# A change to a kernel

A Trainium2 kernel in raw Bass. Each change is traced through the code before it is run; then its result is given, and at the end why.

## The inputs

The reference program's inputs, by name, type and shape:

~~~text
x: float32 [64, 64, 512]
itok_B_0_7: int32 [64]
L0_cond_Wg: float32 [512, 2048]
L0_cond_Wu: float32 [512, 2048]
L0_cond_Wd: float32 [2048, 512]
L0_cond_Ag: float32 [8, 512, 16]
L0_cond_Bg: float32 [8, 16, 2048]
L0_cond_Au: float32 [8, 512, 16]
L0_cond_Bu: float32 [8, 16, 2048]
L0_cond_Ad: float32 [8, 2048, 16]
L0_cond_Bd: float32 [8, 16, 512]
L1_cond_weights: float32 [8, 64, 64]
~~~

## The kernel

This version passes the check below. Parts that the changes do not touch are left out, as marked.

~~~python
from contextlib import ExitStack
import concourse.bass as bass
from concourse import mybir
F32 = mybir.dt.float32
F32R = mybir.dt.float32r
I32 = mybir.dt.int32
ALU = mybir.AluOpType
ACT = mybir.ActivationFunctionType
P = 128
BATCH, SEQ, D, I = 64, 64, 512, 2048
ADAPTERS, RANK = 8, 16
CH = I // P
KT = D // P
GROUPS, GT, HALF = 4, 1024, 512
STEPS = GROUPS * CH
SLOTS = GT // SEQ
QUADS, QS = 4, 4
QT, QR = QS * SEQ, QS * RANK
LATE_T = 5
BLK = 2 * HALF
WB = 2 * P
PIECE = 2
PIECES = CH // PIECE
BC = 2 * WB
GATHER = SLOTS * 16
PAIRS, KC = 16, CH // 2
PPG = PAIRS // GROUPS
HD = D // 2
TR = 2 * RANK
WHI, AHI, WLO, ALO = 0, HD, HD + TR, 2 * HD + TR
WIDE, SLIM = 2 * HD + 2 * TR, 2 * HD
# ... lines 32 to 38 stand in the diff
WD_ORDER = (WDT1, WD11, WDT2, WDN4, WD21, WDT3, WD22)
AD_SLOTS = (WD11, WDT1, WDN4, WD21)
AD_SLOT_AFTER = ((4, 5, 6, 6), (1, 2, 4, 5))
KIB4 = 4096
def cond_resid_kernel(nc, x, xg, idx, packed, wd, a_gu, b_gu, a_d, b_d, w1, slot_mask, tok_mask, eye, out):
    ctx = ExitStack()
    with ctx:
        def sem(name):
            return ctx.enter_context(nc.semaphore(name))
        slab = ctx.enter_context(nc.sbuf_tensor("slab", [P, 53208], F32))
        base = nc.sbuf_base - 53208 * 4
        def at(name, offset, shape, dt=F32):
            return nc.alloc_sbuf_tensor_at(name, shape, dt, offset=base + offset)
        xst = [at(f"xst{k}", k * KIB4, [P, BLK]) for k in range(8)]
        xo_hi = [at(f"xo_hi{k}", 32768 + k * 8192, [P, BLK], F32R) for k in range(7)]
        xo_lo = [at(f"xo_lo{k}", 32768 + k * 8192 + KIB4, [P, BLK], F32R) for k in range(7)]
        raw = [at(f"raw{i}", 90112 + i * KIB4, [P, 4 * WB]) for i in range(2)]
        wsum = at("wsum", 98304, [P, 4 * WB])
        w_hi = [at(f"w_hi{i}", 102400 + i * 14336, [P, 7 * WB], F32R) for i in range(2)]
        w_lo = [at(f"w_lo{i}", 102400 + i * 14336 + 7168, [P, 7 * WB], F32R) for i in range(2)]
        p1_s = at("p1_s", 131072, [P, HALF])
        p5_s = at("p5_s", 133120, [P, HALF])
        u2_s = at("u2_s", 135168, [P, HALF])
        v22 = at("v22", 137216, [P, HALF])
# ... lines 63 to 69 stand in the diff
        t_f = at("t_f", 202752, [P, QT])
        b_raw = at("b_raw", 188416, [P, PIECE, WB])
        b_hl = at("b_hl", 190464, [P, PIECE, BC], F32R)
        hs1, hs2, hs3 = [at(f"hs{i + 1}", 204800 + i * 2048, [P, HALF]) for i in range(3)]
# ... lines 74 to 78 left out
        smask = at("smask", 211200, [P, QS])
# ... lines 80 to 105 left out
        ps = [ctx.enter_context(nc.psum_tensor(f"ps{i}", [P, 2 * D], F32)) for i in range(4)]
        RA = [ps[0][:, 0:D], ps[2][:, 0:D]]
        RB = [ps[0][:, D:2 * D], ps[2][:, D:2 * D]]
        RC = [ps[1][:, 0:D], ps[3][:, 0:D]]
        RD = ps[3][:, D:2 * D]
        RT = ps[1][:, D:2 * D]
        T_BANKS = [RT, RA[1], RB[1], RC[1]]
        h_dram = nc.dram_tensor("h_dram", (PAIRS, PRODUCTS, P, KC, P), F32, kind="Internal").ap()
        wd_dram = nc.dram_tensor("wd_dram", (2, P, KC, HD), F32, kind="Internal").ap()
# ... lines 115 to 121 stand in the diff
        bq0_hi_done, bq0_lo_done = sem("bq0_hi_done"), sem("bq0_lo_done")
        bq_in = [sem(f"bq_in{i}") for i in range(4)]
# ... lines 124 to 134 stand in the diff
        p1_kept, p5_kept, u2_kept = sem("p1_kept"), sem("p5_kept"), sem("u2_kept")
        c11_done, u3_done, v22_done, c12_done = sem("c11_done"), sem("u3_done"), sem("v22_done"), sem("c12_done")
        silu1_done, silu2_done = sem("silu1_done"), sem("silu2_done")
        h1_done, h2_done = sem("h1_done"), sem("h2_done")
# ... lines 139 to 177 left out
        def x_turn(g, k):
            return 7 * g + X_ORDER[g].index(XOPS[k])
        def piece_of(g, k):
            return PIECES - 1 - k if g % 2 else k
        def chunk_of(s):
            g, c = divmod(s, CH)
# ... lines 184 to 186 left out
        def load_no(s):
            return s - PIECE * (s // CH)
        block = ctx.enter_context(nc.Block())
        @block.sync
# ... lines 191 to 199 stand in the diff
                for k in range(4):
                    sp.dma_start(xst[k][:, :], xg[g, :, k]).then_inc(x_in[k], 16)
            def store_op(s, op, tile, col):
                g, k = s // CH, chunk_of(s) // 2
                sp.dma_start(h_dram[PPG * g:PPG * (g + 1), op, :, k, :].rearrange("q p t -> p q t"),
                             tile[:, col:col + HALF].rearrange("p (q t) -> p q t", q=PPG)).then_inc(h_stored[op], 16)
            def store_even(s):
                sp.wait_ge(h1_done, s + 1)
                store_op(s, H11, h_f[0], 0)
            def store_odd(s):
                sp.wait_ge(h2_done, s + 1)
                store_op(s, H22, h_f[1], HALF)
                sp.wait_ge(h1_done, s + 1)
# ... lines 213 to 234 left out
            def load_wd11():
                sp.wait_ge(x_lo_done, 7 * GROUPS)
                load_parts(WD11, WLO, wd[0])
            def load_wd12():
                sp.wait_ge(x_lo_done, 7 * GROUPS)
                sp.wait_ge(t_lo_done, 2 * QUADS * GROUPS)
# ... lines 241 to 245 left out
            def load_wd21_early():
                sp.wait_ge(x_lo_done, 7 * GROUPS)
# ... lines 248 to 370 left out
                sp.wait_ge(y_done[j], p + 1)
                sp.dma_start(out[p, :, j], xs[p % 3][:, j, :]).then_inc(y_last_stored, 16)
            sp.wait_ge(y_last_stored, 32)
# ... lines 374 to 385 stand in the diff
                pool.dma_start(b_raw[:, :, :], b_gu[(i + 1) % PIECES].rearrange("a r k c -> (a r) k c")).then_inc(b_in, 16)
            def b_lo(i):
                pool.wait_ge(b_hi_done, i + 1)
                pool.tensor_tensor(b_hl[:, :, WB:2 * WB], b_raw[:, :, :], b_hl[:, :, 0:WB].bitcast(F32), ALU.subtract)\
                    .then_inc(b_lo_done, 1)
            def store_b(i):
# ... lines 392 to 402 stand in the diff
                               tile[:, col:col + HALF].rearrange("p (q t) -> p q t", q=PPG)).then_inc(h_stored[op], 16)
            def store_s3(n):
                pool.wait_ge(hs3_done, n + 1)
# ... lines 406 to 446 left out
            def load_mix(p):
# ... lines 448 to 452 left out
                for b in range(QS):
                    a = number(pool, seq_of(p, b))
                    r = SEQ * (b % 2)
                    for part, tile in enumerate((mix_hi, mix_lo)):
                        pool.dma_start(tile[p % 2][r:r + SEQ, b // 2, r:r + SEQ].bitcast(F32),
                                       w1_dram[part, bass.ds(a, 1)].rearrange("a c d -> (a c) d")).then_inc(mix_in[p % 2], 16)
            def store_y(p):
                for j in range(2):
# ... lines 461 to 478 stand in the diff
                if s < PIECES:
                    b_lo(s)
                    store_b(s)
# ... lines 482 to 488 stand in the diff
                    store_tables()
                if s % 2:
# ... lines 491 to 508 left out
        @block.scalar
        def _(act):
# ... lines 511 to 517 stand in the diff
            def hi(dst, src):
                return act.activation(dst, src, ACT.Copy)
            def x_hi(g, k):
# ... lines 521 to 530 stand in the diff
                hi(xo_hi[k][:, :], xst[src][:, :]).then_inc(x_hi_done, 1)
            def w_hi_raw(s):
                act.wait_ge(w_in[s % 2], 16 * (load_no(s) // 2 + 1))
# ... lines 534 to 543 stand in the diff
                    act.wait_ge(b_stored, 16 * i)
                hi(b_hl[:, :, 0:WB], b_raw[:, :, :]).then_inc(b_hi_done, 1)
            def bq0_hi(pair):
                q = slice(2 * pair, 2 * pair + 2)
                act.wait_ge(bq_raw_in[pair], 16 * SLOTS // 2)
                hi(bq[0][:, q, :, 0:WB], bq_raw[:, q, :, :]).then_inc(bq0_hi_done, 1)
            def t_hi(g, q):
                i = g * QUADS + q
                act.wait_ge(t_masked, i + 1)
                if g == 1 and q == 0:
                    act.wait_ge(b_stored, 16 * PIECES)
                if g == GROUPS - 1 and q == 0:
                    act.wait_ge(tab_stored, 16 * 5)
                cols = slice(q * QT, (q + 1) * QT)
                hi(t_st[0][g % 2][0:QR, cols], t_f[0:QR, :]).then_inc(t_hi_done, 1)
# ... lines 559 to 576 stand in the diff
                act.activation(p1_s[:, :], p1_s[:, :], ACT.Silu).then_inc(silu1_done, 1)
            def silu_2(s):
                act.wait_ge(c12_done, s + 1)
                act.activation(u2_s[:, :], u2_s[:, :], ACT.Silu).then_inc(silu2_done, 1)
            def table_hi():
                act.wait_ge(tab_in, 32)
                hi(tab_bd_hi[:, :], tab_bd[:, :]).then_inc(tab_hi_done, 1)
                hi(tab_w1_hi[:, :], tab_w1[:, :]).then_inc(tab_hi_done, 1)
            def wd_hi(op):
# ... lines 586 to 589 left out
                elif op == WDT2:
                    act.wait_ge(t2_done, 4)
                    act.wait_ge(p5_done, STEPS)
# ... lines 593 to 599 left out
            def h_hi(n):
# ... lines 601 to 607 left out
                hi(hh[n % 3][:, :, :], h_raw[n % 4][:, :, :]).then_inc(h_hi_done, 1)
            def ad_hi(p, part):
                op = AD_SLOTS[part]
                if part == 0:
                    act.wait_ge(ad_in, 16 * QS * (p + 1))
                if p == 0:
                    act.wait_ge(wd_hi_done, WD_ORDER.index(op) + 1)
# ... lines 615 to 620 left out
                for w in wd_hl[op]:
                    n = w.shape[1]
                    if op == WDN4:
                        src = ad_diff[:, k:k + n, :].rearrange("p k (s r) -> p k s r", s=2)
                    else:
                        src = ad_raw[:, 2 * j:2 * j + 2, e, k:k + n, :].rearrange("p s k r -> p k s r")
# ... lines 627 to 629 left out
            def td_hi(p, j):
# ... lines 631 to 633 left out
                src = td_m[:, j, :].rearrange("p (s r) -> p s r", s=2)
                hi(td_hl[:, j, :, 0, :], src)
                hi(td_hl[:, j, :, 2, :], src).then_inc(td_hi_done[j], 1)
            def td_turn(p, j):
# ... lines 638 to 642 left out
                ra, rb, rc, rd = banks(p)
                hi(td_t[0:3 * TR, j, :], (rb, rd)[j][0:3 * TR, 3 * P:4 * P]).then_inc(td_t_done[j], 1)
# ... lines 645 to 651 stand in the diff
            def x1_split_hi(p, j):
                if j == 0:
# ... lines 654 to 660 left out
                if p == 0:
                    act.wait_ge(wd_lo_done, WD_ORDER.index(WDT2) + 1)
                hi(x1_hi[:, j, :], xs[p % 3][:, j, :]).then_inc(x1_hi_done[j], 1)
# ... lines 664 to 691 stand in the diff
            hi(eye_r[:, :], eye_f[:, :])
            for s in range(1, STEPS - 1):
                g, c = divmod(s, CH)
                first, last = c == 0 and g > 0, c == CH - 1 and g + 1 < GROUPS
# ... lines 696 to 698 left out
                if more:
                    w_hi_raw(s + 1)
# ... lines 701 to 716 left out
                late = LATE_T if g == 0 else 0
# ... lines 718 to 778 left out
        def _(dve):
            def lo(dst, src, hi):
                return dve.tensor_tensor(dst, src, hi.bitcast(F32), ALU.subtract)
            def x_add(g, k, half):
                dst, a, b, op = ((T3, B22, B12, ALU.subtract), (T1, B12, B11, ALU.subtract),
                                 (T2, B22, T1, ALU.subtract), (NT4, B21, T2, ALU.subtract))[k]
                for src in (a, b):
                    if src < 4:
                        dve.wait_ge(x_in[src], 16 * (g + 1))
                    else:
                        dve.wait_ge(x_added[src], g + 1)
                cols = slice(0, BLK) if half is None else slice(half * HALF, (half + 1) * HALF)
                m = dve.tensor_tensor(xst[dst][:, cols], xst[a][:, cols], xst[b][:, cols], op)
                if half != 0:
                    m.then_inc(x_added[dst], 1)
            def x_lo(g, k):
                dve.wait_ge(x_hi_done, x_turn(g, k) + 1)
                lo(xo_lo[k][:, :], xst[XOPS[k]][:, :], xo_hi[k][:, :]).then_inc(x_lo_done, 1)
            def w_add(s, k):
                r = raw[s % 2]
                c = [r[:, i * WB:(i + 1) * WB] for i in range(4)]
                w = [wsum[:, i * WB:(i + 1) * WB] for i in range(4)]
# ... lines 801 to 820 stand in the diff
                lo(w_lo[s % 2][:, b:b + 2 * WB], wsum[:, a:a + 2 * WB], w_hi[s % 2][:, b:b + 2 * WB])\
                    .then_inc(w_lo_done, 1)
            def t_mask(g, q):
                i = g * QUADS + q
                dve.wait_ge(t_done, i + 1)
                if i:
                    dve.wait_ge(t_lo_done, 2 * i)
                bank = T_BANKS[q] if g == 0 else RT
                dve.tensor_tensor(t_f[:, :].rearrange("p (b t) -> p b t", t=SEQ),
                                  bank[:, 0:QT].rearrange("p (b t) -> p b t", t=SEQ),
                                  smask[:, :].unsqueeze(2).to_broadcast([P, QS, SEQ]), ALU.mult).then_inc(t_masked, 1)
            def t_lo(g, q):
                i = g * QUADS + q
                cols = slice(q * QT, (q + 1) * QT)
                gate, up = t_st[0][g % 2], t_st[1][g % 2]
                dve.wait_ge(t_hi_done, 2 * i + 1)
                lo(gate[QR:P, cols], t_f[0:QR, :], gate[0:QR, cols]).then_inc(t_lo_done, 1)
                dve.wait_ge(t_hi_done, 2 * i + 2)
# ... lines 839 to 859 stand in the diff
                    dve.wait_ge(bq0_lo_done, 2)
                elif s % 2:
# ... lines 862 to 867 left out
                dve.wait_ge(v22_done, s + 1)
                dve.tensor_tensor(h_f[s % 2][:, HALF:GT], u2_s[:, :], v22[:, :], ALU.mult).then_inc(h2_done, 1)
            def make_h1(s):
# ... lines 871 to 875 left out
                dve.tensor_tensor(h_f[s % 2][:, 0:HALF], RA[s % 2], p1_s[:, :], ALU.mult).then_inc(h1_done, 1)
            def make_s3(n):
                dve.wait_ge(h1_done, 2 * n + 1)
                dve.wait_ge(h2_done, 2 * n + 1)
                if n:
                    dve.wait_ge(h_stored[HS3], 16 * n)
                dve.tensor_tensor(hs3[:, :], h_f[0][:, 0:HALF], h_f[0][:, HALF:GT], ALU.subtract).then_inc(hs3_done, 1)
            def make_s1(n):
                dve.wait_ge(h2_done, 2 * n + 2)
                if n:
                    dve.wait_ge(h_stored[HS1], 16 * n)
                dve.tensor_tensor(hs1[:, :], h_f[0][:, HALF:GT], h_f[1][:, HALF:GT], ALU.add).then_inc(hs1_done, 1)
            def make_s2(n):
# ... lines 889 to 891 left out
                dve.tensor_tensor(hs2[:, :], hs1[:, :], h_f[0][:, 0:HALF], ALU.subtract).then_inc(hs2_done, 1)
            def make_s4(n):
                dve.wait_ge(hs2_done, n + 1)
                dve.wait_ge(h1_done, 2 * n + 2)
                dve.wait_ge(h_stored[HS2], 16 * (n + 1))
                dve.tensor_tensor(hs2[:, :], h_f[1][:, 0:HALF], hs2[:, :], ALU.subtract).then_inc(hs4_done, 1)
            def table_lo():
                dve.wait_ge(tab_hi_done, 2)
                dve.tensor_tensor(tab_bd[:, :], tab_bd[:, :], tab_bd_hi[:, :].bitcast(F32), ALU.subtract).then_inc(tab_lo_done, 1)
                dve.tensor_tensor(tab_w1[:, :], tab_w1[:, :], tab_w1_hi[:, :].bitcast(F32), ALU.subtract).then_inc(tab_lo_done, 1)
# ... lines 902 to 904 left out
            def wd_t1(m):
# ... lines 906 to 908 left out
                dve.tensor_tensor(out_t1, quarter(WDT1, m, 0), quarter(WD11, m, WLO), ALU.subtract).then_inc(t1_done, 1)
# ... lines 910 to 947 left out
            def ad_lo(p, part):
# ... lines 949 to 952 left out
                for w in wd_hl[op]:
                    n = w.shape[1]
                    if op == WDN4:
                        src = ad_diff[:, k:k + n, :].rearrange("p k (s r) -> p k s r", s=2)
                    else:
                        src = ad_raw[:, 2 * j:2 * j + 2, e, k:k + n, :].rearrange("p s k r -> p k s r")
# ... lines 959 to 1019 left out
            def x1_split_lo(p, j):
                dve.wait_ge(x1_hi_done[j], p + 1)
                lo(x1_lo[:, j, :], xs[p % 3][:, j, :], x1_hi[:, j, :]).then_inc(x1_lo_done[j], 1)
            def make_y(p, j):
                dve.wait_ge(mixed[j], p + 1)
                ra, rb, rc, rd = banks(p)
                dve.tensor_tensor(xs[p % 3][:, j, :], (rb, rd)[j], xs[p % 3][:, j, :], ALU.add).then_inc(y_done[j], 1)
# ... lines 1027 to 1064 stand in the diff
                more = fresh(s + 1)
                make_h2(s - 1)
                make_h1(s - 1)
# ... lines 1068 to 1088 left out
                late = LATE_T if g == 0 else 0
# ... lines 1090 to 1209 left out
        def _(pe):
            def prod(bank, s, w, k, start):
                a = w * WB
                for kk in range(2):
                    wc, xc = slice(a + kk * P, a + (kk + 1) * P), slice(kk * HALF, (kk + 1) * HALF)
                    st = w_hi[s % 2][:, wc], w_lo[s % 2][:, wc]
                    mv = xo_hi[k][:, xc], xo_lo[k][:, xc]
                    pe.matmul(bank, st[0], mv[0], start=start and kk == 0, stop=False, skip_group_check=True)
                    pe.matmul(bank, st[0], mv[1], start=False, stop=False, skip_group_check=True)
                    m = pe.matmul(bank, st[1], mv[0], start=False, stop=kk == 1, skip_group_check=True)
                return m
            def lora(bank, s, u, pair, start):
                g, c = divmod(s, CH)
                b = bq[(s // PIECE) % 2]
                for part in range(2):
                    for i in range(2):
                        q = pair * 2 + i
                        a = part * WB + u * P
                        m = pe.matmul(bank[:, i * QT:(i + 1) * QT], b[:, q, c % PIECE, a:a + P],
                                      t_st[u][g % 2][:, q * QT:(q + 1) * QT], start=start and part == i == 0,
                                      stop=part == i == 1, skip_group_check=True)
# ... lines 1231 to 1237 stand in the diff
                bank = T_BANKS[q] if g == 0 else RT
                if g:
                    pe.wait_ge(t_masked, i if q else 1)
                a = aq[q if g == 0 else 0]
                n = slice((q % 2) * QT, (q % 2 + 1) * QT)
                for k in range(KT):
                    src = xst[(B11, B12, B21, B22)[2 * (k // 2) + q // 2]][:, (k % 2) * HALF:(k % 2 + 1) * HALF]
# ... lines 1245 to 1302 stand in the diff
                if s % PIECE == 0:
                    n = s // PIECE
                    pe.wait_ge(bq_in[n % 4], GATHER * (n // 4 + (n % 4 > 0)))
                if new:
# ... lines 1307 to 1313 stand in the diff
                if s >= 2:
                    pe.wait_ge(c11_done, s - 1)
                if new:
# ... lines 1317 to 1333 stand in the diff
                lora(RA[par], s, 1, 0, False).then_inc(p4_done, 1)
                late = LATE_T if g == 0 else 0
                if 4 <= c - late < 8 and g + 1 < GROUPS:
                    lora_a(g + 1, c - late - 4)
# ... lines 1338 to 1342 left out
            def down(n, k, start):
                p, i = divmod(n, PRODUCTS)
                ra, rb, rc, rd = banks(p)
                bank = {H11: ra, HS1: rc, H22: rd, HS2: ra, H12: rb, HS3: ra, HS4: rc}[i]
# ... lines 1347 to 1352 left out
            def turn(p, j):
                pe.wait_ge(td_lo_done[j], p + 1)
                ra, rb, rc, rd = banks(p)
                pe.matmul((rb, rd)[j][0:3 * TR, 3 * P:4 * P], td_hl[:, j, :, :, :].rearrange("p s e r -> p (s e r)"),
                          eye_r[:, :], start=False, stop=False, skip_group_check=True).then_inc(td_turned[j], 1)
            def lora_down(p, j, half, bank):
                pe.wait_ge(td_t_done[j], p + 1)
                pe.wait_ge(bd_in[p % 2], 16 * QS * (p // 2 + 1))
                return pe.matmul(bank[:, 0:HD], td_t[0:3 * TR, j, :], bd_m[p % 2][0:3 * TR, j, half * HD:(half + 1) * HD],
                                 start=False, stop=True, skip_group_check=True)
            def mix_tile(p, j):
                pe.wait_ge(mix_in[p % 2], 16 * 2 * QS * (p // 2 + 1))
                pe.wait_ge(x1_lo_done[j], p + 1)
                ra, rb, rc, rd = banks(p)
                bank = (rb, rd)[j]
                pe.matmul(bank, mix_hi[p % 2][:, j, :], x1_hi[:, j, :], start=True, stop=False)
                pe.matmul(bank, mix_lo[p % 2][:, j, :], x1_hi[:, j, :], start=False, stop=False)
                pe.matmul(bank, mix_hi[p % 2][:, j, :], x1_lo[:, j, :], start=False, stop=True).then_inc(mixed[j], 1)
# ... lines 1371 to 1373 left out
            for n in range(PAIRS * PRODUCTS):
                p, i = divmod(n, PRODUCTS)
                ra, rb, rc, rd = banks(p)
                if n == 0:
                    pe.wait_ge(h1_done, STEPS - 1)
                    pe.wait_ge(c11_done, STEPS - 1)
                    pe.wait_ge(c12_done, STEPS - 1)
                if n == PRODUCTS:
                    pe.wait_ge(h1_done, STEPS)
                    pe.wait_ge(c11_done, STEPS)
                    pe.wait_ge(c12_done, STEPS)
                    pe.wait_ge(v22_done, STEPS)
# ... lines 1386 to 1389 left out
                if p == 0:
                    pe.wait_ge(wd_lo_done, WD_ORDER.index(i) + 1)
                if i in AD_SLOTS:
                    pe.wait_ge(ad_lo_done, 4 * p + AD_SLOTS.index(i) + 1)
# ... lines 1394 to 1421 left out
def kernel(x, itok_B_0_7, L0_cond_Wg, L0_cond_Wu, L0_cond_Wd, L0_cond_Ag, L0_cond_Bg, L0_cond_Au,
# ... lines 1423 to 1431 left out
    def lora_a(a, n):
        return np.asarray(a).reshape(ADAPTERS, n, P, RANK).transpose(2, 0, 1, 3)
    def by_chunk(b):
        return np.asarray(b).reshape(ADAPTERS, RANK, PIECES, PIECE, P)
    arrays = {
        "x": ar(xf.reshape(GROUPS, 2, PPG, P, D).transpose(0, 2, 3, 1, 4).reshape(PAIRS, P, 2, D)),
        "xg": ar(xf.reshape(GROUPS, 2, HALF, 2, 2, P).transpose(0, 5, 3, 1, 4, 2).reshape(GROUPS, P, 4, BLK)),
        "idx": ar(np.asarray(itok_B_0_7).reshape(1, BATCH)),
        "packed": ar(np.concatenate([quarter(L0_cond_Wg, 0), quarter(L0_cond_Wg, 1), quarter(L0_cond_Wu, 1),
# ... lines 1441 to 1447 stand in the diff
                  .reshape(ADAPTERS, P, CH * RANK)),
        "b_d": ar(np.asarray(L0_cond_Bd).reshape(P, D)),
        "w1": ar(np.asarray(L1_cond_weights).reshape(P, 2 * P)),
        "slot_mask": (np.arange(P)[:, None] % QS == np.arange(QS)[None, :]).astype(np.float32),
        "tok_mask": (np.arange(P)[:, None] // SEQ == np.arange(TR)[None, :] // RANK).astype(np.float32),
# ... lines 1453 to 1462 left out
~~~

## The check

Each version is built for the chip and then run in the instruction-level simulator with its race detector on. The run must end, and the outputs must be finite and agree with the reference within bounds. A version can fail by a data race, a semaphore race, a deadlock, NaN or inf, wrong values, a read of memory that it has not written, or a refusal by the build. The simulator fills memory that was never written with NaN and refuses most reads of bytes that still belong to an earlier tile.

## Change 1, to the kernel above

~~~diff
--- before.py
+++ after.py
@@ -32,7 +32,7 @@
 B11, B12, B21, B22, T1, T2, T3, NT4 = range(8)
 A11, A12, A22, S1, S2, S3, S4 = range(7)
 XOPS = (B11, T1, T2, B21, T3, B22, NT4)
-X_ORDER = [(B11, B21, T1, T2, T3, B22, NT4)] + [XOPS] * (GROUPS - 1)
+X_ORDER = [(B11, B21, B22, T1, T2, T3, NT4)] + [XOPS] * (GROUPS - 1)
 PRODUCTS = 7
 H11, HS1, H22, HS2, H12, HS3, HS4 = range(PRODUCTS)
 WD11, WDT1, WDN4, WDT2, WD21, WDT3, WD22 = range(PRODUCTS)
@@ -63,7 +63,8 @@
         h_f = [at(f"h_f{i}", 139264 + i * KIB4, [P, GT]) for i in range(2)]
         bq = [at(f"bq{i}", 147456 + i * 16384, [P, QUADS, PIECE, BC], F32R) for i in range(2)]
         t_st = [[at(f"t_st{u}{i}", 180224 + i * 8192 + u * KIB4, [P, GT], F32R) for i in range(2)] for u in range(2)]
-        a_all = at("a_all", 196608, [P, ADAPTERS, KT * 2, RANK])
+        a_raw = [at("a_raw", 196608, [P, QS, KT * 2, RANK])] + [at(f"a_raw_first{q}", 131072 + q * 2048, [P, QS, KT * 2, RANK])
+                                                              for q in range(QUADS)]
         aq = [at("aq", 200704, [P, KT * 2, RANK, QS])] + [at(f"aq{q}", 202752 + q * 2048, [P, KT * 2, RANK, QS])
                                                         for q in range(1, QUADS)]
         bq_raw = at("bq_raw", 139264, [P, QUADS, PIECE, WB])
@@ -115,7 +116,8 @@
         bd_dram = nc.dram_tensor("bd_dram", (ADAPTERS, 3, RANK, D), F32, kind="Internal").ap()
         w1_dram = nc.dram_tensor("w1_dram", (2, ADAPTERS, SEQ, SEQ), F32, kind="Internal").ap()
         b_dram = nc.dram_tensor("b_dram", (PIECES, ADAPTERS, RANK, PIECE * BC), F32, kind="Internal").ap()
-        idx_in, a_in, const_in = sem("idx_in"), sem("a_in"), sem("const_in")
+        idx_in, const_in = sem("idx_in"), sem("const_in")
+        a_in = [sem(f"a_in{q}") for q in range(QUADS)]
         x_in = [sem(f"x_in{k}") for k in range(4)]
         w_in = [sem(f"w_in{i}") for i in range(2)]
         b_in, b_stored, bq_raw_in = sem("b_in"), sem("b_stored"), [sem(f"bq_raw_in{i}") for i in range(2)]
@@ -124,11 +126,11 @@
         h_stored = [sem(f"h_stored{i}") for i in range(PRODUCTS)]
         hs1_done, hs2_done, hs3_done, hs4_done = sem("hs1_done"), sem("hs2_done"), sem("hs3_done"), sem("hs4_done")
         x_added = {k: sem(f"x_added_{n}") for k, n in ((T1, "t1"), (T2, "t2"), (T3, "t3"), (NT4, "nt4"))}
-        t3_first = sem("t3_first")
+        b12_hi_done, b12_lo_done = sem("b12_hi_done"), sem("b12_lo_done")
         x_hi_done, x_lo_done = sem("x_hi_done"), sem("x_lo_done")
         w_added, w_hi_done, w_lo_done = sem("w_added"), sem("w_hi_done"), sem("w_lo_done")
         b_hi_done, b_lo_done = sem("b_hi_done"), sem("b_lo_done")
-        a_gathered, t_done, t_masked = sem("a_gathered"), sem("t_done"), sem("t_masked")
+        a_ordered, t_done, t_masked = sem("a_ordered"), sem("t_done"), sem("t_masked")
         t_hi_done, t_lo_done = sem("t_hi_done"), sem("t_lo_done")
         p1_done, p2_done, p3_done, p4_done = sem("p1_done"), sem("p2_done"), sem("p3_done"), sem("p4_done")
         p5_done, p6_done, p7_done, l22_done = sem("p5_done"), sem("p6_done"), sem("p7_done"), sem("l22_done")
@@ -191,9 +193,11 @@
         def _(sp):
             def load_w(s):
                 n = load_no(s)
-                if n >= 2:
+                if n == 2:
+                    sp.wait_ge(w_lo_done, 3)
+                if n >= 3:
                     sp.wait_ge(w_lo_done, 3 * (n - 2) + 1)
-                    sp.wait_ge(w_added, 4 * (n - 1))
+                    sp.wait_ge(w_added, 4 * (n - 2))
                 sp.dma_start(raw[s % 2][:, :], packed[chunk_of(s)]).then_inc(w_in[s % 2], 16)
             def load_x(g):
                 sp.wait_ge(x_lo_done, 7 * g)
@@ -374,12 +378,14 @@
         @block.gpsimd
         def _(pool):
             def gather_a(g, q):
-                if g:
-                    pool.wait_ge(t_done, g * QUADS + q)
                 for s in range(QS):
                     a = number(pool, g * SLOTS + q * QS + s)
-                    pool.tensor_copy(aq[q if g == 0 else 0][:, :, :, s], a_all[:, bass.ds(a, 1), :, :].rearrange("p a k r -> p (a k) r"))\
-                        .then_inc(a_gathered, 1)
+                    pool.dma_start(a_raw[0 if g else q + 1][:, s, :, :].rearrange("p k r -> p (k r)"),
+                                   a_gu[bass.ds(a, 1)].rearrange("a p c -> (a p) c")).then_inc(a_in[q], 16)
+            def order_a(g, q):
+                pool.wait_ge(a_in[q], 16 * QS * (g + 1))
+                pool.wait_ge(t_done, g * QUADS + q)
+                pool.tensor_copy(aq[0][:, :, :, :], a_raw[0][:, :, :, :].rearrange("p s k r -> p k r s")).then_inc(a_ordered, 1)
             def load_b(i):
                 if i:
                     pool.wait_ge(b_lo_done, i)
@@ -392,11 +398,6 @@
                 pool.wait_ge(b_lo_done, i + 1)
                 pool.dma_start(b_dram[(i + 1) % PIECES].rearrange("a r c -> (a r) c"),
                                b_hl[:, :, :].bitcast(F32).rearrange("p k c -> p (k c)")).then_inc(b_stored, 16)
-            def bq0_lo(pair):
-                q = slice(2 * pair, 2 * pair + 2)
-                pool.wait_ge(bq0_hi_done, pair + 1)
-                pool.tensor_tensor(bq[0][:, q, :, WB:2 * WB], bq_raw[:, q, :, :], bq[0][:, q, :, 0:WB].bitcast(F32),
-                                   ALU.subtract).then_inc(bq0_lo_done, 1)
             def store_sum(s, op, tile, col):
                 g, k = s // CH, chunk_of(s) // 2
                 pool.dma_start(h_dram[PPG * g:PPG * (g + 1), op, :, k, :].rearrange("q p t -> p q t"),
@@ -461,18 +462,14 @@
                     pool.wait_ge(y_done[j], p + 1)
                     pool.dma_start(out[p, :, j], xs[p % 3][:, j, :]).then_inc(y_stored[p % 3], 16)
             load_b(0)
-            pool.wait_ge(x_in[B12], 16)
-            pool.wait_ge(x_in[B22], 16)
-            pool.tensor_tensor(xst[T3][:, :], xst[B22][:, :], xst[B12][:, :], ALU.subtract).then_inc(t3_first, 1)
+            pool.wait_ge(idx_in, 16)
+            for q in range(2):
+                gather_a(0, q)
             b_lo(0)
             store_b(0)
-            pool.wait_ge(idx_in, 16)
-            pool.wait_ge(a_in, 16)
-            for q in range(QUADS):
+            for q in range(2, QUADS):
                 gather_a(0, q)
             load_b(1)
-            for pair in range(2):
-                bq0_lo(pair)
             for s in range(1, STEPS):
                 g, c = divmod(s, CH)
                 late = LATE_T if g == 0 else 0
@@ -482,7 +479,9 @@
                     if s + 1 < PIECES:
                         load_b(s + 1)
                 if g + 1 < GROUPS and 4 <= c - late < 8:
-                    gather_a(g + 1, c - late - 4)
+                    order_a(g + 1, c - late - 4)
+                if g + 1 < GROUPS and 3 <= c - late < 7:
+                    gather_a(g + 1, c - late - 3)
                 if s == 2 * CH:
                     load_tables()
                 if s == 2 * CH + 3:
@@ -511,7 +510,6 @@
             act.dma_start(idx_i[0:1, :], idx).then_inc(idx_in, 16)
             act.dma_start(xst[B21][:, :], xg[0, :, B21]).then_inc(x_in[B21], 16)
             act.dma_start(xst[B22][:, :], xg[0, :, B22]).then_inc(x_in[B22], 16)
-            act.dma_start(a_all[:, :, :, :], a_gu).then_inc(a_in, 16)
             act.dma_start(smask[:, :], slot_mask).then_inc(const_in, 16)
             act.dma_start(tmask[:, :], tok_mask).then_inc(const_in, 16)
             act.dma_start(eye_f[:, :], eye).then_inc(const_in, 16)
@@ -521,10 +519,10 @@
                 src = XOPS[k]
                 if src < 4:
                     act.wait_ge(x_in[src], 16 * (g + 1))
-                elif g == 0 and src == T3:
-                    act.wait_ge(t3_first, 1)
                 else:
-                    act.wait_ge(x_added[src], g if src == T3 else g + 1)
+                    act.wait_ge(x_added[src], g + 1)
+                if g == 0 and src == NT4:
+                    act.wait_ge(p7_done, 1)
                 if g:
                     freed = (p1_done, p5_done, p6_done, p2_done, p7_done, p3_done, p4_done)[k]
                     act.wait_ge(freed, CH * g)
@@ -534,10 +532,20 @@
                 if s >= 2:
                     act.wait_ge(p4_done, s - 1)
                 hi(w_hi[s % 2][:, 0:3 * WB], raw[s % 2][:, 0:3 * WB]).then_inc(w_hi_done, 1)
+            def w_hi_first(part):
+                act.wait_ge(w_in[0], 16)
+                cols = (slice(0, WB), slice(WB, 3 * WB), slice(3 * WB, 4 * WB))[part]
+                hi(w_hi[0][:, cols], raw[0][:, cols]).then_inc(w_hi_done, 1)
+            def x_hi_b12():
+                act.wait_ge(x_in[B12], 16)
+                hi(xo_hi[6][:, :], xst[B12][:, :]).then_inc(b12_hi_done, 1)
             def w_hi_sum(s, half):
-                act.wait_ge(w_added, 4 * load_no(s) + 3 + half)
+                act.wait_ge(w_added, 4 * (load_no(s) - 1) + 3 + half)
                 a = half * 2 * WB
                 hi(w_hi[s % 2][:, 3 * WB + a:5 * WB + a], wsum[:, a:a + 2 * WB]).then_inc(w_hi_done, 1)
+            def order_a_first(q):
+                act.wait_ge(a_in[q], 16 * QS)
+                hi(aq[q][:, :, :, :], a_raw[q + 1][:, :, :, :].rearrange("p s k r -> p k r s")).then_inc(a_ordered, 1)
             def b_hi(i):
                 act.wait_ge(b_in, 16 * (i + 1))
                 if i:
@@ -559,18 +567,16 @@
                 hi(t_st[1][g % 2][QR:P, cols], t_f[QR:P, :]).then_inc(t_hi_done, 1)
             def keep_p1(s):
                 act.wait_ge(p1_done, s + 1)
-                if s:
-                    act.wait_ge(h1_done, s)
+                act.wait_ge(h1_done, s)
                 act.activation(p1_s[:, :], RA[s % 2], ACT.Copy).then_inc(p1_kept, 1)
             def keep_p5(s):
                 act.wait_ge(p5_done, s + 1)
-                if s:
-                    act.wait_ge(u3_done, s)
+                if s >= 2:
+                    act.wait_ge(u3_done, s - 1)
                 act.activation(p5_s[:, :], RC[s % 2], ACT.Copy).then_inc(p5_kept, 1)
             def keep_u2(s):
                 act.wait_ge(p6_done, s + 1)
-                if s:
-                    act.wait_ge(h2_done, s)
+                act.wait_ge(h2_done, s)
                 act.activation(u2_s[:, :], RA[s % 2], ACT.Copy).then_inc(u2_kept, 1)
             def silu_1(s):
                 act.wait_ge(c11_done, s + 1)
@@ -645,7 +651,7 @@
             def clear_mix():
                 act.wait_ge(mix_zero, 1)
                 act.wait_ge(h1_done, STEPS)
-                act.wait_ge(u3_done, STEPS)
+                act.wait_ge(u3_done, STEPS - 1)
                 for i in range(2):
                     hi(mix_hi[i][:, :, :], zeros[:, :, :]).then_inc(mix_clear, 1)
                     hi(mix_lo[i][:, :, :], zeros[:, :, :]).then_inc(mix_clear, 1)
@@ -664,28 +670,30 @@
             def x_first(op):
                 x_hi(0, XOPS.index(op))
             x_first(B11)
-            w_hi_raw(0)
+            w_hi_first(0)
+            w_hi_first(1)
             x_first(B21)
+            w_hi_first(2)
+            x_hi_b12()
+            x_first(B22)
+            order_a_first(0)
             b_hi(0)
-            w_hi_sum(0, 0)
-            keep_p1(0)
+            w_hi_raw(1)
+            order_a_first(1)
             x_first(T1)
+            bq0_hi(0)
             x_first(T2)
-            w_hi_sum(0, 1)
+            t_hi(0, 0)
+            order_a_first(2)
+            w_hi_sum(1, 0)
+            t_hi(0, 1)
+            order_a_first(3)
+            bq0_hi(1)
+            t_hi(0, 2)
             x_first(T3)
-            x_first(B22)
-            t_hi(0, 0)
-            keep_p5(0)
+            w_hi_sum(1, 1)
+            t_hi(0, 3)
             x_first(NT4)
-            t_hi(0, 1)
-            keep_u2(0)
-            w_hi_raw(1)
-            t_hi(0, 2)
-            bq0_hi(0)
-            w_hi_sum(1, 0)
-            t_hi(0, 3)
-            w_hi_sum(1, 1)
-            bq0_hi(1)
             silu_1(0)
             silu_2(0)
             act.wait_ge(const_in, 48)
@@ -801,20 +809,39 @@
                 n = load_no(s)
                 if k == 0:
                     dve.wait_ge(w_in[s % 2], 16 * (n // 2 + 1))
-                    if n:
-                        dve.wait_ge(w_hi_done, 3 * n)
+                    dve.wait_ge(w_hi_done, 3 * n)
                     dve.tensor_tensor(w[0], c[3], c[2], ALU.add).then_inc(w_added, 1)
                 if k == 1:
                     dve.tensor_tensor(w[2], c[0], c[3], ALU.subtract).then_inc(w_added, 1)
                 if k == 2:
-                    dve.wait_ge(w_added, 4 * n + 1)
+                    dve.wait_ge(w_added, 4 * n - 3)
                     dve.tensor_tensor(w[1], w[0], c[0], ALU.subtract).then_inc(w_added, 1)
                 if k == 3:
-                    dve.wait_ge(w_added, 4 * n + 3)
+                    dve.wait_ge(w_added, 4 * n - 1)
                     dve.tensor_tensor(w[3], c[1], w[1], ALU.subtract).then_inc(w_added, 1)
             def w_lo_raw(s):
                 dve.wait_ge(w_hi_done, 3 * load_no(s) + 1)
                 lo(w_lo[s % 2][:, 0:3 * WB], raw[s % 2][:, 0:3 * WB], w_hi[s % 2][:, 0:3 * WB]).then_inc(w_lo_done, 1)
+            def w_lo_first(part):
+                dve.wait_ge(w_hi_done, part + 1)
+                cols = (slice(0, WB), slice(WB, 3 * WB), slice(3 * WB, 4 * WB))[part]
+                lo(w_lo[0][:, cols], raw[0][:, cols], w_hi[0][:, cols]).then_inc(w_lo_done, 1)
+            def x_lo_b12():
+                dve.wait_ge(b12_hi_done, 1)
+                lo(xo_lo[6][:, :], xst[B12][:, :], xo_hi[6][:, :]).then_inc(b12_lo_done, 1)
+            def bq0_lo(pair):
+                q = slice(2 * pair, 2 * pair + 2)
+                dve.wait_ge(bq0_hi_done, pair + 1)
+                lo(bq[0][:, q, :, WB:2 * WB], bq_raw[:, q, :, :], bq[0][:, q, :, 0:WB]).then_inc(bq0_lo_done, 1)
+            def keep_c11_first():
+                dve.wait_ge(p2_done, 1)
+                dve.tensor_copy(p1_s[:, :], RB[0]).then_inc(c11_done, 1)
+            def keep_c22_first():
+                dve.wait_ge(l22_done, 1)
+                dve.tensor_copy(v22[:, :], RD).then_inc(v22_done, 1)
+            def keep_c12_first():
+                dve.wait_ge(p3_done, 1)
+                dve.tensor_copy(u2_s[:, :], RC[0]).then_inc(c12_done, 1)
             def w_lo_sum(s, half):
                 dve.wait_ge(w_hi_done, 3 * load_no(s) + 2 + half)
                 a, b = half * 2 * WB, 3 * WB + half * 2 * WB
@@ -839,21 +866,20 @@
                 lo(up[0:QR, cols], t_f[QR:P, :], up[QR:P, cols]).then_inc(t_lo_done, 1)
             def make_c11(s):
                 dve.wait_ge(p2_done, s + 1)
-                dve.wait_ge(p1_kept, s + 1)
+                dve.wait_ge(p1_kept, s)
                 dve.tensor_tensor(p1_s[:, :], RB[s % 2], p1_s[:, :], ALU.add).then_inc(c11_done, 1)
             def make_u3(s):
                 dve.wait_ge(p7_done, s + 1)
-                dve.wait_ge(p5_kept, s + 1)
-                if s:
-                    dve.wait_ge(h2_done, s)
+                dve.wait_ge(p5_kept, s)
+                dve.wait_ge(h2_done, s)
                 dve.tensor_tensor(v22[:, :], RA[s % 2], p5_s[:, :], ALU.add).then_inc(u3_done, 1)
             def make_c22(s):
                 dve.wait_ge(l22_done, s + 1)
-                dve.wait_ge(u3_done, s + 1)
+                dve.wait_ge(u3_done, s)
                 dve.tensor_tensor(v22[:, :], RD, v22[:, :], ALU.add).then_inc(v22_done, 1)
             def make_c12(s):
                 dve.wait_ge(p3_done, s + 1)
-                dve.wait_ge(u2_kept, s + 1)
+                dve.wait_ge(u2_kept, s)
                 dve.tensor_tensor(u2_s[:, :], RC[s % 2], u2_s[:, :], ALU.add).then_inc(c12_done, 1)
             def make_h2(s):
                 if s < 2:
@@ -1027,38 +1053,39 @@
             def x_first(op):
                 x_lo(0, XOPS.index(op))
             x_first(B11)
-            w_lo_raw(0)
+            w_lo_first(0)
+            w_lo_first(1)
             x_first(B21)
-            for k in range(4):
-                w_add(0, k)
+            w_lo_first(2)
+            x_lo_b12()
+            x_first(B22)
             x_add(0, 1, None)
-            w_lo_sum(0, 0)
             x_add(0, 2, None)
-            x_first(T1)
-            x_first(T2)
-            w_lo_sum(0, 1)
-            dve.wait_ge(const_in, 48)
-            t_mask(0, 0)
-            x_first(T3)
-            t_lo(0, 0)
-            x_add(0, 3, None)
-            x_first(B22)
-            t_mask(0, 1)
-            x_first(NT4)
-            t_lo(0, 1)
             for k in range(4):
                 w_add(1, k)
             w_lo_raw(1)
+            x_first(T1)
+            bq0_lo(0)
+            dve.wait_ge(const_in, 48)
+            t_mask(0, 0)
+            x_first(T2)
+            t_lo(0, 0)
+            w_lo_sum(1, 0)
+            t_mask(0, 1)
+            x_add(0, 0, None)
+            t_lo(0, 1)
             t_mask(0, 2)
-            make_u3(0)
+            bq0_lo(1)
             t_lo(0, 2)
-            w_lo_sum(1, 0)
             t_mask(0, 3)
+            x_first(T3)
             t_lo(0, 3)
+            x_add(0, 3, None)
             w_lo_sum(1, 1)
-            make_c11(0)
-            make_c22(0)
-            make_c12(0)
+            keep_c11_first()
+            x_first(NT4)
+            keep_c22_first()
+            keep_c12_first()
             for s in range(1, STEPS - 1):
                 g, c = divmod(s, CH)
                 first, last = c == 0 and g > 0, c == CH - 1 and g + 1 < GROUPS
@@ -1231,7 +1258,7 @@
                 return m
             def lora_a(g, q):
                 i = g * QUADS + q
-                pe.wait_ge(a_gathered, QS * (i + 1))
+                pe.wait_ge(a_ordered, i + 1)
                 if q == 0:
                     for k in range(4):
                         pe.wait_ge(x_in[k], 16 * (g + 1))
@@ -1245,58 +1272,69 @@
                     m = pe.matmul(bank[:, 0:QT], a[:, k * 2:k * 2 + 2, :, :].rearrange("p u r s -> p (u r s)"),
                                   src[:, n], start=k == 0, stop=k == KT - 1)
                 m.then_inc(t_done, 1)
+            def ready(op):
+                pe.wait_ge(x_lo_done, x_turn(0, XOPS.index(op)) + 1)
+            def plain(bank, w, k, start, x_hi_sem, x_lo_sem, x_count, w_count):
+                wc = [slice(w * WB + kk * P, w * WB + (kk + 1) * P) for kk in range(2)]
+                xc = [slice(kk * HALF, (kk + 1) * HALF) for kk in range(2)]
+                pe.wait_ge(w_hi_done, w_count)
+                pe.wait_ge(x_hi_sem, x_count)
+                for kk in range(2):
+                    pe.matmul(bank, w_hi[0][:, wc[kk]], xo_hi[k][:, xc[kk]], start=start and kk == 0, stop=False,
+                              skip_group_check=True)
+                pe.wait_ge(x_lo_sem, x_count)
+                for kk in range(2):
+                    pe.matmul(bank, w_hi[0][:, wc[kk]], xo_lo[k][:, xc[kk]], start=False, stop=False, skip_group_check=True)
+                pe.wait_ge(w_lo_done, w_count)
+                for kk in range(2):
+                    m = pe.matmul(bank, w_lo[0][:, wc[kk]], xo_hi[k][:, xc[kk]], start=False, stop=kk == 1,
+                                  skip_group_check=True)
+                return m
             def step_0():
-                def ready(op):
-                    pe.wait_ge(x_lo_done, x_turn(0, XOPS.index(op)) + 1)
-                pe.wait_ge(w_lo_done, 1)
-                ready(B11)
-                prod(RA[0], 0, A11, 0, True).then_inc(p1_done, 1)
-                ready(B21)
-                prod(RB[0], 0, A12, 3, True)
+                a11, a12, a22, a21 = range(4)
+                plain(RB[0], a11, 0, True, x_hi_done, x_lo_done, 1, 1).then_inc(p1_done, 1)
+                plain(RB[0], a12, 3, False, x_hi_done, x_lo_done, 2, 2).then_inc(p5_done, 1)
+                plain(RA[0], a22, 3, True, x_hi_done, x_lo_done, 2, 2).then_inc(p6_done, 1)
+                plain(RA[0], a21, 0, False, x_hi_done, x_lo_done, 1, 3)
                 lora_a(0, 0)
+                plain(RC[0], a11, 6, True, b12_hi_done, b12_lo_done, 1, 1)
+                plain(RD, a21, 6, True, b12_hi_done, b12_lo_done, 1, 3).then_inc(p7_done, 1)
                 lora_a(0, 1)
-                pe.wait_ge(w_lo_done, 2)
-                ready(T1)
-                prod(RC[0], 0, S1, 1, True).then_inc(p5_done, 1)
+                plain(RC[0], a12, 5, False, x_hi_done, x_lo_done, 3, 2)
                 lora_a(0, 2)
-                pe.wait_ge(p1_kept, 1)
-                ready(T2)
-                prod(RA[0], 0, S2, 2, False).then_inc(p6_done, 1)
+                plain(RD, a22, 5, False, x_hi_done, x_lo_done, 3, 2)
                 lora_a(0, 3)
-                pe.wait_ge(u2_kept, 1)
-                pe.wait_ge(w_lo_done, 3)
-                ready(T3)
-                prod(RA[0], 0, S3, 4, False).then_inc(p7_done, 1)
-                pe.wait_ge(p5_kept, 1)
-                ready(B22)
-                prod(RC[0], 0, S4, 5, False)
-                pe.wait_ge(u3_done, 1)
-                ready(NT4)
-                prod(RA[0], 0, A22, 6, False)
                 pe.wait_ge(bq0_lo_done, 1)
                 pe.wait_ge(t_lo_done, 4)
                 lora(RB[0], 0, 0, 0, False).then_inc(p2_done, 1)
                 lora(RA[0], 0, 1, 0, False).then_inc(p4_done, 1)
+                first_product(1)
                 pe.wait_ge(bq0_lo_done, 2)
                 pe.wait_ge(t_lo_done, 2 * QUADS)
-                lora(RD, 0, 1, 1, True).then_inc(l22_done, 1)
+                lora(RD, 0, 1, 1, False).then_inc(l22_done, 1)
                 lora(RC[0], 0, 0, 1, False).then_inc(p3_done, 1)
+            def first_product(s):
+                g, c = divmod(s, CH)
+                pe.wait_ge(w_lo_done, 3 * load_no(s) + 1)
+                if c == 0:
+                    pe.wait_ge(x_lo_done, 7 * g + 1)
+                if s == 1:
+                    pe.wait_ge(t_masked, QUADS)
+                if s >= 2:
+                    pe.wait_ge(h1_done, s - 1)
+                prod(RA[s % 2], s, A11, 0, True).then_inc(p1_done, 1)
             def step(s):
                 g, c = divmod(s, CH)
                 par = s % 2
                 new = c == 0
                 n_w = load_no(s)
-                pe.wait_ge(w_lo_done, 3 * n_w + 1)
-                if new:
-                    pe.wait_ge(x_lo_done, 7 * g + 1)
-                if s == 1:
-                    pe.wait_ge(t_masked, QUADS)
-                if s >= 2:
-                    pe.wait_ge(h1_done, s - 1)
-                prod(RA[par], s, A11, 0, True).then_inc(p1_done, 1)
+                if s > 1:
+                    first_product(s)
                 pe.wait_ge(w_lo_done, 3 * n_w + 2)
                 if new:
                     pe.wait_ge(x_lo_done, 7 * g + 2)
+                if s == 1:
+                    ready(T1)
                 if s >= 2:
                     pe.wait_ge(c12_done, s - 1)
                 prod(RC[par], s, S1, 1, True).then_inc(p5_done, 1)
@@ -1307,7 +1345,9 @@
                     pe.wait_ge(t_lo_done, 2 * QUADS * (g + 1))
                 pe.wait_ge(v22_done, s)
                 lora(RD, s, 1, 1, True).then_inc(l22_done, 1)
-                pe.wait_ge(p1_kept, s + 1)
+                pe.wait_ge(p1_kept, s)
+                if s == 1:
+                    ready(T2)
                 if new:
                     pe.wait_ge(x_lo_done, 7 * g + 3)
                 prod(RA[par], s, S2, 2, False).then_inc(p6_done, 1)
@@ -1317,17 +1357,21 @@
                     pe.wait_ge(x_lo_done, 7 * g + 4)
                 prod(RB[par], s, A12, 3, True)
                 lora(RB[par], s, 0, 0, False).then_inc(p2_done, 1)
-                pe.wait_ge(u2_kept, s + 1)
+                pe.wait_ge(u2_kept, s)
                 pe.wait_ge(w_lo_done, 3 * n_w + 3)
+                if s == 1:
+                    ready(T3)
                 if new:
                     pe.wait_ge(x_lo_done, 7 * g + 5)
                 prod(RA[par], s, S3, 4, False).then_inc(p7_done, 1)
-                pe.wait_ge(p5_kept, s + 1)
+                pe.wait_ge(p5_kept, s)
                 if new:
                     pe.wait_ge(x_lo_done, 7 * g + 6)
                 prod(RC[par], s, S4, 5, False)
                 lora(RC[par], s, 0, 1, False).then_inc(p3_done, 1)
-                pe.wait_ge(u3_done, s + 1)
+                pe.wait_ge(u3_done, s)
+                if s == 1:
+                    ready(NT4)
                 if new:
                     pe.wait_ge(x_lo_done, 7 * g + 7)
                 prod(RA[par], s, A22, 6, False)
@@ -1441,7 +1485,7 @@
                                      quarter(L0_cond_Wu, 0)], axis=2)),
         "wd": ar(np.asarray(L0_cond_Wd).reshape(KC, 2, P, 2, HD).transpose(1, 3, 2, 0, 4).reshape(4, P, KC, HD)),
         "a_gu": ar(np.stack([lora_a(L0_cond_Ag, KT), lora_a(L0_cond_Au, KT)], axis=3)
-                   .reshape(P, ADAPTERS, KT * 2, RANK)),
+                   .reshape(P, ADAPTERS, KT * 2 * RANK).transpose(1, 0, 2)),
         "b_gu": ar(np.stack([by_chunk(L0_cond_Bg), by_chunk(L0_cond_Bu)], axis=4)
                    .transpose(2, 0, 1, 3, 4, 5).reshape(PIECES, ADAPTERS, RANK, PIECE, WB)),
         "a_d": ar(lora_a(L0_cond_Ad, CH).reshape(P, ADAPTERS, KC, 2, RANK).transpose(1, 0, 3, 2, 4)
~~~

### Trace

1. Hunks in diff order.
- `X_ORDER[0]` becomes B11, B21, B22, T1, T2, T3, NT4.
- `a_all` becomes `a_raw[0]` (196608) and four first-group tiles at 131072 + 2048q.
- Semaphores: `a_in` becomes four, `a_ordered` replaces `a_gathered`, `b12_hi_done`/`b12_lo_done` replace `t3_first`.
- `load_w` gets new counts.
- Pool: `gather_a` is now DMAs into `a_raw`, `order_a` is new, `bq0_lo` and the T3 subtraction leave.
- Act: split first weights, B12 into `xo_hi[6]`, `order_a_first`, shifted keep counts, new prologue.
- Vector: matching `lo` halves, `keep_*_first`, shifted counts.
- PE: `step_0` becomes eight plain products, `first_product(1)` moves up.
- Host: `a_gu` is transposed to (8, 128, 128).

2. Layout. `a_raw` is 4*8*16*4 = 2048 bytes, 196608 to 198656, inside the old `a_all`. The first tiles cover 131072 to 139264, which is `p1_s`, `p5_s`, `u2_s`, `v22`. Does a kept value overwrite one before Act orders it? `keep_c11_first` waits `p2_done` 1. PE reaches that after `lora_a(0, 3)`, which waits `a_ordered` 4, so all four reads are over. `u2_s` and `v22` are written later still. `p5_s` is first written in `keep_p5(1)`, behind `p5_done` 2.

3. New operands. The DMA source `a_gu[ds(a,1)]` as (a p) c is [128, 128], and the target is k r = 8*16 = 128 columns. `order_a` reads p s k r as p k r s into [P, 8, 16, 4]; shapes agree. Both are SBUF, legal on Pool and Act. `idx_in` is awaited before the first `number`.

4. Weights. The first chunk gives `w_hi_done` 3 and `w_lo_done` 3 but no `w_added`. Load 1: `w_add` waits `w_hi_done` 3, k = 2 waits `w_added` 1, k = 3 waits 3. `w_hi_sum(1,0)` waits 3, the count once w[0], w[2], w[1] are written, and half 1 waits 4. `load_w` n = 2 waits `w_lo_done` 3, covering all of raw[0]. n = 3 waits `w_lo_done` 4 and `w_added` 4, exactly load 1. At general n, 4(n-2) is every sum of the load being replaced.

5. X operands. Act and Vector both run B11, B21, B22, T1, T2, T3, NT4, matching `x_turn(0, ·)` 0 to 6; PE uses counts 1, 2, 3. B12 borrows slot 6. Could NT4 overwrite it early? Act waits `p7_done` 1, signalled by the last `plain` that reads slot 6; the Trainium skill says matmuls complete in program order, and PE waited `b12_lo_done` before. T3 now increments `x_added[T3]` in the prologue, so its count becomes g + 1, as the wait asks.

6. Arithmetic and banks of `step_0`. RB0 = A11·B11 + A12·B21, RA0 = A22·B21 + A21·B11, RC0 = A11·B12 + A12·B22, RD = A21·B12 + A22·B22. The packed order ends in `Wu,0`, which is index 3, so a21 is right. Each bank starts once, and every `lora` there has start False. `first_product(1)` writes RA[1], which is T_BANKS[1], after `t_masked` 4. RD starts again in step 1 after `v22_done` 1.

7. Counts shifted by one: `p1_kept`, `p5_kept`, `u2_kept`, `u3_done` have no step 0 increment. At s = 1 PE waits each at 1, Act makes them at s = 1, and `make_c11(1)` waits `p1_kept` 1. At s = 2 `keep_p5` waits `u3_done` 1. The tail waits `u3_done` STEPS - 1 = 63, which is reachable. `bq0_lo` on Vector precedes `make_h2(0)`, whose printed s < 2 branch waits `bq0_lo_done` 2, protecting `bq_raw`.

8. Can the prologue cycle? `t_mask(0,2)` needs `t_done` 3, hence `a_ordered` 3 from `order_a_first(2)`, hence `a_in[2]`, hence Pool past `store_b(0)`, hence `b_hi(0)`, which Act issues before. `t_lo(0,2)` needs `t_hi(0,2)` behind `order_a_first(3)` and `bq0_hi(1)`; neither waits on later Vector work. `t_lo(0,3)` needs `t_hi(0,3)` behind T3 and `w_hi_sum(1,1)`, whose sources are earlier. NT4 needs `x_add(0,3)` and `p7_done`, both earlier. No cycle on the printed lines.

9. Steady gathers. In group 0 late = 5: at c = 8 `gather_a(1, 0)` fills `a_raw[0]`. At c = 9 Pool issues `order_a(1, 0)`, then `gather_a(1, 1)`. The order waits `a_in[0]` 128 and `t_done` 4, then `pool.tensor_copy(aq[0]..., a_raw[0]...)` increments `a_ordered` to 5. The next call runs `number` and `pool.dma_start(a_raw[0 if g else q + 1][:, s, :, :]...)`, again `a_raw[0]`, at slots 0 to 3.

10. What orders that DMA write after the copy's read? `gather_a` has lost its `t_done` wait and has none on `a_ordered`. The preceding `t_done` and `a_in[0]` waits stand before the copy, so they say nothing of its end. The Trainium skill's GPSIMD reference says completion of a Pool instruction gates what waits on its semaphore, and does not hold back the next; cores proceed separately. Its PSUM page says a sequencer waits only for dispatch of earlier engine instructions. The body of `number` is left out; nothing printed shows it waiting for `a_ordered`.

11. Comparison inside the file: `load_b` waits `b_lo_done` before its DMA overwrites `b_raw`, which Pool's own subtraction read. The same pairing here lacks that wait. It repeats at c = 10 and 11, and in groups 1 and 2 at c = 4, 5, 6. The c = 3 gather instead follows a copy whose `a_ordered` PE awaited long before, with later Pool waits depending on PE.

12. Weighing: weights, X operands, counts, banks and prologue order close. The write of `a_raw[0]` by `gather_a(1, 1)` against the read in `order_a(1, 0)` stays unordered on the printed lines. A race detector should report it before any value is compared, even where DMA latency would hide it. Doubt remains over whether Pool's own DMA start counts as ordered behind its copy, and over the unseen `number`.

Verdict before the run: it fails with a data race (chance of passing: 30 in 100).

### Result

The version failed with a data race.

~~~text
RaceCondition: Single-core race (core 0)
WRITE(a_raw_90) without proper synchronization with prior op READ(a_raw_90) which is Pool instruction #65, but this WRITE is only synchronized with Pool instructions through #55. The current op is SDMA packets on SWDGE queue 0 (qPoolDynamic) engines 0,1,2,3,4,5,6,7,8,9,10,11,12,13,14,15 (#51 on engine 0).
Prior Instruction I-6389 :  PL TensorCopy wait:S[t_done]>=4 out=[dt.float32@aq_95_set:[[512, 128], [1, 512]]] in=[dt.float32@a_raw_90_set:[[512, 128], [1, 128], [128, 4]]]  update:S[a_ordered]++1
Current Instruction I-6403 :  PL DMACopy out=[dt.float32@a_raw_90_set:[[512, 128], [1, 128]], R64[Pool_bcreg0_lo:Pool_bcreg0_hi]] in=[dt.float32@a_gu_set:R[Pool_tmp_6401][[128, 128], [1, 128]], R64[Pool_bcreg0_lo:Pool_bcreg0_hi]] queue=qPoolDynamic mode=Copy oob_is_err=True cce_op=AluOpType.bypass single_packet=False ant_dge_precooked=False  update:S[a_in1]+=16
~~~

## Trying a fix

Steps 9 and 10 found it. I-6389 is the `tensor_copy` of `order_a(1, 0)` (`t_done` >= 4); I-6403 is a DMA of `gather_a(1, 1)` (`a_in1`) into the same `a_raw[0]`. The repair must order each reuse after the preceding copy: `a_ordered` reaching `g * QUADS + q` before the gather.

~~~diff
--- before.py
+++ after.py
@@ -379,4 +379,6 @@
         def _(pool):
             def gather_a(g, q):
+                if g:
+                    pool.wait_ge(a_ordered, g * QUADS + q)
                 for s in range(QS):
                     a = number(pool, g * SLOTS + q * QS + s)
~~~

Act supplies counts 1 to 4 and `order_a(g, q)` supplies 4g + q + 1, so the new wait names exactly the copy before each gather, across group boundaries too. Pool has already issued that copy, and its inputs do not need the waiting gather, so no cycle arises. Later increments follow the wait in Pool. The run stopped in group 0, so shifted counts at later group changes or left-out tail waits might still hide a fault. Chance of passing: 82 in 100.

The patched version passed the check.

The run confirms that `a_ordered` closes the reported race and that no other fault surfaces in the simulator; the patched version was not run on a chip. The patch cures the fault, giving up the overlap of each group copy with the next gather. The forecast's "Pool has already issued that copy" is false at (1, 0): Act supplies count 4 there, and no copy has yet read `a_raw[0]`.

## Why change 1 failed

The deciding rule comes from the Trainium skill's GPSIMD reference: a Pool instruction's completion gates what waits on its semaphore, and does not hold back the next Pool instruction. Before the change nothing overwrote the copies' source in these lines: `a_all` was loaded once, and `t_done` guarded their destination `aq[0]`. What a chip would do with this pair is not run.

The trace in hindsight. The verdict before the run was right. Steps 9 and 10 decided it. The counts recompute: `a_in[0]` 16 * 4 * 2 = 128, `t_done` 4, `a_ordered` 5, with repeats at c = 10 and 11, and at c = 4, 5, 6 in groups 1 and 2. One detail of step 7 is wrong, though it does not touch the verdict: it says that Act makes all four counts at s = 1, but `u3_done` is incremented by Vector, in `make_u3`; Act makes `p1_kept`, `p5_kept` and `u2_kept`. The result settles step 12's doubt: the checker does not take Pool's DMA as ordered behind Pool's earlier copy, and the unseen `number` supplied no such order. Step 11's remark on the c = 3 gather leans partly on left-out Pool calls; the patched version covers that gather too, with `a_ordered` 8 at (2, 0). Step 8's absence of a cycle also rested on printed lines, and the patched version's pass confirms that the prologue completes in the simulator.

To carry over. When DMAs refill a staging tile that a Pool copy reads, check that each later DMA waits on that copy's completion semaphore, or on a count that is itself ordered after the copy's completion, or stands behind an explicit drain of Pool that follows the copy; waits placed before the copy do not cover its read, even when Pool issues both.
